# A change to a kernel

A Trainium2 kernel in raw Bass. Each change is traced through the code before it is run; then its result is given, and at the end why.

## The inputs

From the reference program:

~~~python
kernel_name = 'mk_flamingo_gated_d2_seqx_r8_3856e9'
~~~

The reference program's inputs, by name, type and shape:

~~~text
x: float32 [4, 256, 256]
ctx_512: float32 [4, 256, 64]
mask_SxS2_bk1: bool [256, 256]
mask_BxS2_bf0: bool [4, 256]
g_xattn: float32 [2]
g_ffn: float32 [2]
L0_xattn_Wq: float32 [64, 64]
L0_xattn_bq: float32 [64]
L0_xattn_Wk: float32 [64, 64]
L0_xattn_bk: float32 [64]
L0_ffn_router_w: float32 [8, 256]
L0_ffn_shared_gate: float32 [176, 256]
L0_ffn_shared_up: float32 [176, 256]
L0_ffn_shared_down: float32 [256, 176]
L0_ffn_w_gate: float32 [8, 176, 256]
L0_ffn_w_up: float32 [8, 176, 256]
L0_ffn_w_down: float32 [8, 256, 176]
L1_xattn_Wq: float32 [2048, 256]
L1_xattn_w_kc_q: float32 [16, 128, 192]
L1_xattn_w_kc_kv: float32 [16, 128, 64]
L1_xattn_W_qr: float32 [16, 192, 64]
L1_xattn_W_kr: float32 [16, 64, 64]
L1_xattn_Wo: float32 [256, 2048]
L1_ffn_Wr: float32 [256, 8]
L1_ffn_Wg: float32 [8, 256, 256]
L1_ffn_Wu: float32 [8, 256, 256]
L1_ffn_Wd: float32 [8, 256, 256]
~~~

## The kernel

This version passes the check below. Parts that the changes do not touch are left out, as marked.

~~~python
from contextlib import ExitStack
import numpy as np
import concourse.bass as bass
from concourse import mybir
ALU = mybir.AluOpType
ACT = mybir.ActivationFunctionType
F32 = mybir.dt.float32
F32R = mybir.dt.float32r
BF16 = mybir.dt.bfloat16
U8 = mybir.dt.uint8
U32 = mybir.dt.uint32
I32 = mybir.dt.int32
AX = mybir.AxisListType
P = 128
B, S, H = 4, 256, 256
T = S // P
HC = H // P
DC = 64
NE = 8
I0 = 176
J0 = NE * I0 // P
NH = 16
NP = NH // 2
KD, CQ, R = 128, 192, 64
# ... lines 25 to 36 left out
def take(stage, n=1):
    while n != 0:
        if next(stage, "over") == "over":
            assert n is None
            return
        n = n and n - 1
def spread(a, n, b, m):
    for _, s in sorted([((i + 0.5) / n, 0) for i in range(n)] + [((i + 0.5) / m, 1) for i in range(m)]):
# ... lines 45 to 68 stand in the diff
            take(before)
# ... lines 70 to 93 left out
    before, a, heads, w, p, t = a, attn1(B - 1), [ffn1_head(b) for b in range(B)], weights(), plan(), tiles()
# ... lines 95 to 119 left out
    for _ in range(3):
# ... lines 121 to 132 left out
def expert_pieces():
    out = []
    for e in range(NE):
        lo, hi = e * I0, (e + 1) * I0
# ... lines 137 to 140 left out
def flamingo(nc, d, out):
    ctx = ExitStack()
    with ctx:
        def sb(name, shape, dt=F32):
            return ctx.enter_context(nc.sbuf_tensor(name, shape, dt))
        def sem(name):
            return ctx.enter_context(nc.semaphore(name))
        ident = sb("ident", [P, P])
        ident_b = sb("ident_b", [P, P], BF16)
        sel = sb("sel", [P, NH * P], F32R)
# ... lines 151 to 156 left out
        bq0 = sb("bq0", [DC, 1])
        bk0 = sb("bk0", [DC, 1])
        SG = 2 * I0 + NE
        wr1 = sb("wr1", [P, HC, NE])
# ... lines 161 to 167 stand in the diff
        veps = sb("veps", [P, B, T])
# ... lines 169 to 175 stand in the diff
        lgm = sb("lgm", [P, T, NE])
# ... lines 177 to 185 left out
        kv = sb("kv", [P, B * T, DC + 1])
        Kh = sb("Kh", [P, B * S], F32R)
        Kl = sb("Kl", [P, B * S], F32R)
        negm = sb("negm", [P, T, NH])
        negmT = sb("negmT", [P, S], F32R)
        f_d = sb("fold_d", [P, T * H])
# ... lines 192 to 194 left out
        cx = f3A[:, 0:512].rearrange("p (n c) -> p n c", n=B * T)
        cos = f3A[:, 512:640].rearrange("p (t c) -> p t c", t=T)
        sin = f3A[:, 640:768].rearrange("p (t c) -> p t c", t=T)
        accs = f3A[:, 768:1280]
# ... lines 199 to 204 left out
        first = sb("first", [P, 2, NE])
# ... lines 206 to 219 left out
        ranked = sb("ranked", [P, NS * T, 2, NE])
# ... lines 221 to 234 stand in the diff
        NXIN = 4
# ... lines 236 to 238 left out
        def passing(name, shape, dt=F32):
            return layer1.enter_context(nc.sbuf_tensor(name, shape, dt))
# ... lines 241 to 244 left out
        Mq = passing("Mq", [P, 2, HC, NH * DC], F32R)
        w_sgu = passing("w_sgu", [P, HC, SG])
        w_sd = passing("w_sd", [P, 2, H])
        NW, ND = HC * NE * I0, len(PIECES) * H
        late = passing("late", [P, 2 * NW + ND], BF16)
        wg0, wu0 = (late[:, n * NW:(n + 1) * NW].rearrange("p (c n) -> p c n", c=HC) for n in range(2))
        wd0 = late[:, 2 * NW:].rearrange("p (n h) -> p n h", h=H)
        late32 = late[:, :].bitcast(F32)
        mask_add = late32[:, NW:NW + 2048].rearrange("p (n t s) -> p n t s", n=B, t=T)
# ... lines 254 to 263 left out
        cxT = early[0:DC, 0:1024]
        qkT = early[0:DC, 1024:2048].rearrange("p (n a s) -> p n a s", n=2, a=2)
        mask_u8 = early[:, 2048:2048 + 384].bitcast(U8)
        mask_s = mask_u8[:, 0:512].rearrange("p (t s) -> p t s", t=T)
        mask_k = mask_u8[:, 512:1536].rearrange("p (b s) -> p b s", b=B)
# ... lines 269 to 280 stand in the diff
        gv = sb("gv", [P, 2, H])
# ... lines 282 to 296 left out
        bank = [ctx.enter_context(nc.psum_tensor(f"bank{i}", [P, 512], F32)) for i in range(8)]
        def rows(bk):
# ... lines 299 to 306 stand in the diff
        ld_ga = [sem(f"ld_ga_{n}") for n in range(NGA)]
        zeroed = sem("zeroed")
        stored_a = sem("stored_a")
        scattered = sem("scattered")
        y_out = [sem(f"y_out_{n}") for n in range(2)]
        stored = sem("stored")
        S_ = {}
        for n in ("neg_half_set mask_f mask_sum var_eps rstd_ready "
                  "rope_step kT_ready k_hi k_split stats_done fx_ready f0_ready f2_ready f3_ready zero_set perm_set qk_sb qk_ready s0_ready "
# ... lines 316 to 322 stand in the diff
            S_[n] = sem(n)
        cnt = {}
        def done(ins, name, k=1):
            cnt[name] = cnt.get(name, 0) + k
            ins.then_inc(S_[name], k)
        def own(eng, name):
            eng.wait_ge(S_[name], cnt[name])
        def loaded(eng, *names):
            for n in names:
                eng.wait_ge(ld[n], n_ld[n])
        block = ctx.enter_context(nc.Block())
        def load(eng, dst, src, name):
            n_ld[name] += 16
            eng.dma_start(dst, src).then_inc(ld[name], 16)
        FILLS0 = J0 + NE
        def wait_fill0(pe, b, i):
            n = b * FILLS0 + i - 2
            if n >= 0:
                pb, k = divmod(n, FILLS0)
                if k < J0:
                    pe.wait_ge(S_["gu_sb"], pb * J0 + k + 1)
                else:
                    pe.wait_ge(S_["de_sb"], pb * NE + k - J0 + 1)
# ... lines 346 to 377 left out
        def ctx_left(eng, n):
# ... lines 379 to 384 stand in the diff
            return bank[i % 2]
# ... lines 386 to 393 left out
        def w1_free(eng, e):
            if e < 5:
                eng.wait_ge(S_["w_used"], 8 * B)
# ... lines 397 to 407 left out
        def _(sp):
# ... lines 409 to 414 left out
            for b in range(B):
# ... lines 416 to 442 stand in the diff
            load(sp, starts[:], d["starts"], "sort")
            load(sp, first[:], d["first"], "sort")
            sp.wait_ge(S_["zero_set"], 1)
            sp.dma_start(xs.rearrange("(n p) h -> p n h", p=P), zero[:, None, :].to_broadcast([P, SORTED, H])).then_inc(zeroed, 16)
# ... lines 447 to 482 left out
        def _(pool):
# ... lines 484 to 486 left out
            load(pool, mask_k.rearrange("p b k -> p (b k)"), d["mask_k"].to_broadcast([P, B * S]), "mask")
            done(pool.memset(neg_half[:], -0.5), "neg_half_set")
# ... lines 489 to 494 stand in the diff
            done(pool.tensor_scalar(veps[:], mv[:, :, :, 1], EPS, None, ALU.add), "var_eps")
            own(pool, "var_eps")
            done(pool.tensor_tensor(rstd[:].rearrange("p b t -> p (b t)"), veps[:].rearrange("p b t -> p (b t)"),
                                    neg_half[:], ALU.pow), "rstd_ready")
# ... lines 499 to 506 stand in the diff
                own(pool, "rstd_ready")
                done(pool.tensor_scalar(veps[:, b], mv[:, b, :, 1], EPS, None, ALU.add), "var_eps")
# ... lines 509 to 525 left out
            def gather():
                for par in range(2):
                    pool.wait_ge(y_out[par], 16 * ((SORTED + 1 - par) // 2))
# ... lines 529 to 539 left out
            def store(b):
                pool.wait_ge(S_["acc_ready"], 2 * T * (b + 1))
# ... lines 542 to 547 stand in the diff
                cv, rv, kvv = (w.rearrange("p (b t) c -> p b t c", b=B) for w in (cx, rot, kv[:]))
                done(pool.memset(kv[:, :, DC:DC + 1], 1.0), "rope_step")
                done(pool.tensor_tensor(rv[:, :, :, 0:h2], cv[:, :, :, h2:DC], tab(sin, 0, h2), ALU.mult), "rope_step")
                done(pool.tensor_tensor(rv[:, :, :, h2:DC], cv[:, :, :, 0:h2], tab(sin, h2, h2), ALU.mult), "rope_step")
# ... lines 552 to 562 stand in the diff
                if b:
                    own(pool, "cT_lo")
                own(pool, "rstd_ready")
                for n in range(4):
                    pool.wait_ge(S_["q_full"], 4 * b + n + 1)
                    for par in range(2):
# ... lines 569 to 571 left out
                        lo = slice(DC * (1 - par), DC * (1 - par) + DC)
# ... lines 573 to 579 left out
            for n, b in enumerate(LN_ORDER):
                if n in X2 and b:
# ... lines 582 to 595 stand in the diff
                    done(pool.tensor_copy(perm_c[:], xin[:, 0].rearrange("p (a s) -> p a s", a=2)), "perm_set")
# ... lines 597 to 610 left out
                if n == B - 2:
                    pool.wait_ge(S_["s0_masked"], 2 * B)
# ... lines 613 to 615 left out
        def _(act):
            def attn0():
# ... lines 618 to 621 left out
                for b in range(B):
                    act.wait_ge(S_["max0"], b + 1)
# ... lines 624 to 642 stand in the diff
                done(act.activation(flat(fT[:, 0]), bank[0][:], ACT.Copy), "fT0_sb")
# ... lines 644 to 651 left out
                done(act.activation(el[:], lgm[:], ACT.Exp), "router_exp")
                yield
# ... lines 654 to 659 stand in the diff
                if b == 0:
# ... lines 661 to 663 left out
                if b >= 1:
                    act.wait_ge(S_["he_ready"], J0 * b)
                for j in range(J0):
                    act.wait_ge(S_["gu_ready"], b * J0 + j + 1)
# ... lines 668 to 674 left out
                for n in range(8):
                    m = 8 * b + n
                    act.wait_ge(S_["d_ready"], m + 1)
                    if m >= 2:
                        act.wait_ge(S_["cde_ready"], 2 * (m - 1))
# ... lines 680 to 684 left out
            def keys():
                yield
# ... lines 687 to 726 stand in the diff
                act.wait_ge(S_["fT2_ready"], b + 1)
# ... lines 728 to 731 left out
                for n in range(4):
# ... lines 733 to 735 left out
                    for par in range(2):
                        half = slice(DC * par, DC * par + DC)
                        done(act.activation(flat(Qs[half, par, 2 * n:2 * n + 2]), bank1(b, FILL_Q + n)[half, :], ACT.Copy), "q_hi")
                    if b < B - 1:
                        done(act.activation(wait_full(act, b, n), bank1(b, FILL_Q + n)[:], ACT.Copy), "q_full")
# ... lines 741 to 743 left out
                act.wait_ge(S_["mT_ready"], b + 1)
# ... lines 745 to 751 stand in the diff
                        act.wait_ge(S_["sT_ready"], n + 1)
# ... lines 753 to 755 left out
                    if h >= 7 and (h - 7) % 4 == 0:
# ... lines 757 to 761 left out
                        if b < B - 1:
                            done(act.activation(wait_full(act, b, 4 + k), bank_c(b)[:], ACT.Copy), "cT_full")
# ... lines 764 to 767 left out
            def ffn1_head(b):
# ... lines 769 to 772 left out
                else:
                    act.wait_ge(S_["w_used"], 8 * B)
# ... lines 775 to 826 left out
        def _(pe):
            def transpose_f(bk, rows_f, ready):
                for c in range(HC):
                    for t in range(T):
                        ins = pe.transpose(bk[:, c * S + t * P:c * S + (t + 1) * P], rows_f[:, t, c * P:(c + 1) * P], ident[:])
                done(ins, ready)
# ... lines 833 to 842 stand in the diff
                    if b + 1 < B:
                        project(b + 1)
                    pe.wait_ge(S_["qk_sb"], 2 * (b + 1))
# ... lines 846 to 852 stand in the diff
                yield
            def ffn0(b):
                yield
# ... lines 856 to 862 stand in the diff
# ... lines 863 to 865 left out
# ... lines 866 to 872 stand in the diff
# ... lines 873 to 883 left out
                for t in range(T):
                    ins = pe.transpose(bank[0][0:I0 - P, S + t * P:S + (t + 1) * P], hs[:, t, P:I0], ident[:])
                done(ins, "hsT_ready")
# ... lines 887 to 896 stand in the diff
# ... lines 897 to 899 left out
                def weigh(n):
# ... lines 901 to 905 left out
                    pe.wait_ge(S_["cde_ready"], 2 * (m + 1))
# ... lines 907 to 911 left out
                pe.wait_ge(S_["act_const"], 4)
                pe.wait_ge(S_["hsT_sb"], 2 * (b + 1))
                pe.wait_ge(S_["he_ready"], J0 * (b + 1))
                for n in range(8):
                    t, q = n // 4, n % 4
                    bk = wait_fill0(pe, b, J0 + n)
# ... lines 918 to 930 left out
# ... lines 931 to 983 stand in the diff
            def output(b, t, pr):
                if (t, pr) == (0, 0):
                    pe.wait_ge(S_["cT_lo"], 4 * (b + 1))
                    pe.wait_ge(S_["ctx_ready"], NP * (b + 1))
# ... lines 988 to 992 left out
            def attn1(b):
                kb = slice(b * S, (b + 1) * S)
# ... lines 995 to 1003 stand in the diff
                pe.wait_ge(S_["f2_lo"], b + 1)
                for n in range(4):
                    bk = wait_fill1(pe, b, FILL_Q + n)
                    for j in range(2):
                        pr = 2 * n + j
# ... lines 1009 to 1014 left out
                for h in range(NH):
                    par, pr = h % 2, h // 2
                    bk = wait_fill1(pe, b, FILL_S + h)
                    pe.wait_ge(S_["q_split"], 8 * b + 2 * (pr // 2 + 1))
# ... lines 1019 to 1027 left out
                if b:
                    pe.wait_ge(S_["ctx_ready"], NP * b)
# ... lines 1030 to 1033 left out
                def scores_T(h):
                    par, pr = h % 2, h // 2
# ... lines 1036 to 1062 left out
                def turn_ctx(k):
                    pe.wait_ge(S_["ctx_ready"], NP * b + 2 * k + 2)
# ... lines 1065 to 1072 left out
                    for j in range(2):
                        for t in range(T):
                            pr = 2 * k + j
# ... lines 1076 to 1092 left out
            def ffn1_head(b):
# ... lines 1094 to 1101 left out
                else:
                    pe.wait_ge(S_["ctx_ready"], NP * B)
# ... lines 1104 to 1133 left out
            def tiles():
                more = []
                def turn_x(i):
# ... lines 1137 to 1139 left out
                    elif i == 1:
                        pe.wait_ge(S_["de_sb"], NE * B)
# ... lines 1142 to 1146 left out
                def read_table():
                    pe.wait_ge(S_["table_ready"], 1)
                    _, vs = nc.values_load_multi_w_load_instructions(
# ... lines 1150 to 1162 left out
                def gate_up(i):
# ... lines 1164 to 1168 left out
                    if i == 0:
                        pe.wait_ge(S_["de_sb"], NE * B)
                    elif i == 1:
                        pe.wait_ge(S_["y_sum"], B)
# ... lines 1173 to 1215 left out
        def _(dve):
# ... lines 1217 to 1225 left out
            def ln_apply(b, rows_f, sig):
                for t in range(T):
                    done(dve.tensor_scalar(rows_f[:, t], x[:, b, t], mv[:, b, t, 0:1], rstd[:, b, t:t + 1],
                                           ALU.subtract, ALU.mult), sig)
# ... lines 1230 to 1236 left out
            def attn0():
                def qk(b):
# ... lines 1239 to 1260 stand in the diff
                    dve.wait_ge(S_["act_const"], 1)
                    done(dve.reciprocal(small[:, k, 2], small[:, k, 1]), "attn0_step")
# ... lines 1263 to 1348 left out
            def ffn0(b):
# ... lines 1350 to 1355 left out
                if b:
                    dve.wait_ge(S_["gu_ready"], J0 * b)
# ... lines 1358 to 1371 left out
                for j in range(J0):
                    dve.wait_ge(S_["eg_ready"], J0 * b + j + 1)
                    with nc.allow_low_precision(reason="the reference rounds each step of this sigmoid to bfloat16"):
                        done(dve.reciprocal(eg[:, j], eg[:, j]), "e1")
                    if b and j == 0:
                        dve.wait_ge(S_["d_ready"], NE * b)
# ... lines 1378 to 1385 left out
                for n in range(8):
# ... lines 1387 to 1389 left out
                    dve.wait_ge(S_["de_sb"], m + 1)
                    if m >= 2:
                        dve.wait_ge(S_["w_used"], m - 1)
# ... lines 1393 to 1397 left out
                dve.wait_ge(S_["w_used"], 8 * (b + 1))
                done(dve.tensor_tensor(f[:, 0], rows(bank[3]), f[:, 0], ALU.add), "y_sum")
# ... lines 1400 to 1404 left out
            def keys():
                yield
# ... lines 1407 to 1417 stand in the diff
                done(dve.scalar_tensor_tensor(x[:, b], rows(bank[4]), tgate[:, 1:2], x[:, b], ALU.mult, ALU.add), "x3_ready")
                own(dve, "x3_ready")
                later_norm(b)
            def attn1(b):
# ... lines 1422 to 1428 left out
                for n in range(4):
# ... lines 1430 to 1432 left out
                    for par in range(2 if b == B - 1 else 0):
                        hi = slice(DC * par, DC * par + DC)
                        lo = slice(DC * (1 - par), DC * (1 - par) + DC)
# ... lines 1436 to 1454 left out
                for h in range(NH + 4):
                    if h >= 3 and h % 2 and h <= NH + 1:
                        pr = (h - 3) // 2
                        m = NP * b + pr
                        dve.wait_ge(S_["pv_ready"], 2 * (m + 1))
# ... lines 1460 to 1466 stand in the diff
                        done(dve.tensor_tensor(ctxn[:, :, 2 * pr:2 * pr + 2].rearrange("p t a d -> p a t d"), o[:, :, :, 0:DC],
                                               rden[:, m % 2, :, :, None].to_broadcast([P, 2, T, DC]), ALU.mult), "ctx_ready")
# ... lines 1469 to 1535 left out
            def tiles():
# ... lines 1537 to 1541 left out
                def add(n):
# ... lines 1543 to 1599 left out
def down_pieces(w_down):
    rows = w_down.transpose(0, 2, 1).reshape(J0, P, H)
    out = np.zeros((len(PIECES), P, H), w_down.dtype)
    for n, (_, j, lo, hi) in enumerate(PIECES):
        out[n, lo:hi] = rows[j, lo:hi]
    return out
def kernel(**inputs):
# ... lines 1607 to 1610 left out
    arrays = {
# ... lines 1612 to 1616 left out
        "sgT": i["L0_ffn_shared_gate"].T, "suT": i["L0_ffn_shared_up"].T, "rwT": i["L0_ffn_router_w"].T,
# ... lines 1618 to 1629 stand in the diff
        "first": np.broadcast_to(P * np.stack([np.arange(NE, dtype=np.float32), NE - 1 - np.arange(NE, dtype=np.float32)]), (P, 2, NE)),
# ... lines 1631 to 1639 left out
~~~

## The check

Each version is built for the chip and then run in the instruction-level simulator with its race detector on. The run must end, and the outputs must be finite and agree with the reference within bounds. A version can fail by a data race, a semaphore race, a deadlock, NaN or inf, wrong values, a read of memory that it has not written, or a refusal by the build. The simulator fills memory that was never written with NaN and refuses most reads of bytes that still belong to an earlier tile. The race detector takes semaphore waits and drains, with what follows from them, as order. Queue order serves between TensorE's matmuls and transposes, except in the row-tile case below; on another engine it does not order a compute instruction's write after an earlier compute instruction's read, whatever the distance. It also counts as data races, when nothing orders them, two engines on one PSUM bank and 32-partition quadrant, reads included; two matmuls from different row tiles of one tiling mode into one bank and quadrant; and two Pool instructions in which different Q7 cores both read or both write the same 16 partitions, the cores being counted from each operand's start partition. A wait on an engine's compute instruction covers its earlier compute instructions. Most reads of SBUF or PSUM bytes last written under another tensor's name are refused, padding included.

## Change 1, to the kernel above

~~~diff
--- before.py
+++ after.py
@@ -45,24 +45,23 @@
         take((a, b)[s])
 def run_all(attn0, fold, keys, ffn0, attn1, ffn1_head, weights, plan, tiles):
     scores, fo, f, ks, a = attn0(), fold(), ffn0(0), keys(), None
+    take(scores, 2)
+    take(f)
     take(scores)
-    take(fo)
-    take(scores, 2)
+    take(f)
     take(fo)
     take(scores)
     take(f)
-    take(fo)
-    take(ks, 2)
     take(scores)
     take(f)
+    take(fo)
+    take(f)
+    take(fo)
+    spread(f, J0 + 1, fo, 6)
+    take(fo, 2)
     take(ks, None)
-    take(fo)
-    take(f, 3)
-    for n in (3, 3, 2, 2):
-        take(f, n)
-        take(fo)
-    spread(f, J0 + 1 - 10, fo, 4)
-    take(f, NE + 2)
+    spread(f, NE + 2, fo, 4)
+    take(fo, None)
     for b in range(B - 1):
         before, a = a, attn1(b)
         if before:
@@ -161,7 +160,8 @@
         Go = sb("Go", [P, 2, NP, H], F32R)
         probs = sb("probs", [P, 3 * T * S])
         pT = probs[:, :].rearrange("p (n t s) -> p n t s", n=3, t=T)
-        a_kkv = probs[:, 0:NH * DC].rearrange("p (h d) -> p h d", h=NH)
+        ea_s = [probs[:, n * 512:(n + 1) * 512] for n in range(2)]
+        eb_s = [probs[:, 1024 + n * H:1024 + (n + 1) * H] for n in range(2)]
         x = sb("x", [P, B, T, H])
         stats = sb("stats", [P, T, 6])
         mv = sb("mv", [P, B, T, 2])
@@ -169,7 +169,6 @@
         rstd = sb("rstd", [P, B, T])
         f = sb("f", [P, 2, T, H])
         fT = sb("fT", [P, 2, HC, S])
-        sc = fT[:].rearrange("p n c s -> p n (c s)").rearrange("p n (t s) -> p n t s", t=T)
         fTb = sb("fTb", [P, HC, S], BF16)
         small = sb("small", [P, 2, 4, T])
         lg = sb("lg", [P, T, NE])
@@ -221,14 +220,17 @@
         owner = sb("owner", [1, MORE])
         w_at = sb("w_at", [1, 16], I32)
         fold_space = ExitStack()
-        big = fold_space.enter_context(nc.sbuf_tensor("big", [P, 3 * NH * H], F32))
-        a_wq = big[:, 0:4096].rearrange("p (h c) -> p h c", h=NH)
-        a_wo = big[:, 4096:8192].rearrange("p (h c) -> p h c", h=NH)
-        a_kq0 = big[:, 8192:10240].rearrange("p (h k) -> p h k", h=NH)
-        a_kq1 = big[0:R, 10240:12288].rearrange("p (h k) -> p h k", h=NH)
-        mid = fold_space.enter_context(nc.sbuf_tensor("mid", [P, NH // 2 * (CQ + DC)], F32))
-        a_qr = [mid[R * g:R * g + R, 0:NH // 2 * CQ].rearrange("p (h q) -> p h q", h=NH // 2) for g in range(2)]
-        a_kr = [mid[R * g:R * g + R, NH // 2 * CQ:NH // 2 * (CQ + DC)].rearrange("p (h q) -> p h q", h=NH // 2) for g in range(2)]
+        def folding(name, shape):
+            return fold_space.enter_context(nc.sbuf_tensor(name, shape, F32))
+        w_q = folding("w_q", [P, NH, H])
+        w_o = folding("w_o", [P, NH, H])
+        w_kq = folding("w_kq", [P, NH, CQ])
+        w_qra = folding("w_qra", [P, NH, R])
+        w_qrb = folding("w_qrb", [P, NP, R])
+        w_kr = folding("w_kr", [P, NP, DC])
+        w_kv = folding("w_kv", [P, NH, DC])
+        f_s = folding("f_s", [P, 2, H])
+        mt_s = folding("mt_s", [P, 2, H])
         fold_space.close()
         NWIN = 4
         w_in = sb("w_in", [P, NWIN, IC * H])
@@ -269,12 +271,10 @@
         ex = passing("ex", [P, 2, T, S])
         egh = passing("egh", [P, 2 * J0 * S], BF16)
         egh32 = egh[:, :].bitcast(F32)
-        fold_t = accs
-        fold_c0, fold_d = probs[:, 1024:1536], f_d[:, :]
-        fold_c1 = [egh32[0:R, NH * P:NH * P + 512], ex[0:R, 0].rearrange("p t s -> p (t s)")]
         eg, he = (egh[:, n * J0 * S:(n + 1) * J0 * S].rearrange("p (j s) -> p j s", j=J0) for n in range(2))
-        sel32 = egh32[:, 0:NH * P]
         rot = accs.rearrange("p (n c) -> p n c", n=B * T)
+        sc = [accs.rearrange("p (t s) -> p t s", t=T), fT[:, 1].rearrange("p c s -> p (c s)").rearrange("p (t s) -> p t s", t=T)]
+        values0 = [f_d[:, :].rearrange("p (t h) -> p t h", t=T), f[:, 1]]
         layer1.close()
         f3s = sb("f3s", [P, 2, HC * S], F32R)
         gt = sb("gt", [P, 2, H])
@@ -299,8 +299,8 @@
             return bk[:].rearrange("p (t h) -> p t h", t=T)
         def flat(ap):
             return ap.rearrange("p a b -> p (a b)")
-        ld = {n: sem("ld_" + n) for n in ("ident", "sel", "x", "cx", "attn0", "mask", "shared", "wg0", "wu0", "wd0",
-                                          "qr_kr", "kq", "wq", "kkv_wo", "ffn1", "sort")}
+        ld = {n: sem("ld_" + n) for n in ("ident", "x", "cx", "attn0", "mask", "shared", "wg0", "wu0", "wd0",
+                                          "qr_kr", "kq_0", "kq_1", "wq_0", "wq_1", "kkv_wo", "ffn1", "sort")}
         n_ld = {n: 0 for n in ld}
         ld_w1 = [sem(f"ld_w1_{n}") for n in range(NWIN)]
         ld_xin = [sem(f"ld_xin_{n}") for n in range(NXIN)]
@@ -316,7 +316,7 @@
                   "s0_masked max0 exp0 attn0_step x1_ready x2_ready x3_ready half_set w1_hi w1_lo "
                   "fT0_ready fT2_ready fT3_ready fT0_sb f2_hi f2_lo q_full cT_full fT3_sb fTb_ready su_ready gu_ready gu_sb eg_exp eg_ready e1 he_ready "
                   "router_step router_sb router_exp th_ready hs_ready hsT_ready hsT_sb "
-                  "d_ready de_sb cde_ready w_used y_sum c_ready d_fold m_fold g_fold c_sb dfold_sb m_sb g_sb m_lo g_lo act_const "
+                  "d_ready de_sb cde_ready w_used y_sum e_fold ea_sb eb_sb f_fold f_sb mt_fold mt_sb m_fold m_hi m_lo g_fold g_hi g_lo act_const "
                   "q_ready q_hi q_split s_ready m_ready mT_ready mT_sb sT_ready p_ready pv_ready ctx_ready pv_step "
                   "cT_ready cT_hi cT_lo o_ready r1_ready chosen_ready rank_ready plan_step slots_ready table_ready wk_ready "
                   "xT_ready xT_hi xT_lo f3_hi f3_lo comb_ready gu1_ready t1_ready v1_ready h1_ready hT1_ready hT1_hi hT1_lo d1_ready y_sb acc_ready sum_ready").split():
@@ -379,6 +379,16 @@
             eng.wait_ge(S_["cT_full" if n <= 4 * (B - 1) else "cT_lo"], n)
         def bank_v(b, pr):
             return bank[(7, 4)[pr % 2 if b < B - 1 else 0]]
+        def bank_s0(b):
+            return bank[(2, 7)[b % 2]]
+        def bank_k(n):
+            return bank[4 + n]
+        def bank_go(n):
+            return bank[(6, 7, 5)[n % 3]]
+        def fold_out():
+            return bank[7][:, 0:H].rearrange("p (c k) -> p c k", c=HC)
+        def m_of(part, pr):
+            return Mq[:, part, :, pr * P:(pr + 1) * P]
         def bank_c(b):
             return bank[0 if b < B - 1 else 4]
         def bank_x(i):
@@ -416,27 +426,27 @@
                 load(sp, x[:, b], xv[:, b], "x")
             load(sp, ident[:], d["ident"], "ident")
             load(sp, ids[:], d["ids"].to_broadcast([P, NE]), "ident")
-            for g in range(2):
-                load(sp, a_qr[g], d["qrT"][8 * g:8 * g + 8].rearrange("h r q -> r h q"), "qr_kr")
-                load(sp, a_kr[g], d["krT"][8 * g:8 * g + 8].rearrange("h r q -> r h q"), "qr_kr")
-            kq = d["kqT"].rearrange("h q k -> q h k")
-            load(sp, a_kq0, kq[0:P], "kq")
-            load(sp, a_kq1, kq[P:CQ], "kq")
-            load(sp, a_wq, d["L1_xattn_Wq"].rearrange("(h k) c -> k h c", k=KD), "wq")
             load(sp, w_sgu[:, :, 0:I0], d["sgT"].rearrange("(c p) n -> p c n", p=P), "shared")
             load(sp, w_sgu[:, :, I0:2 * I0], d["suT"].rearrange("(c p) n -> p c n", p=P), "shared")
             load(sp, w_sgu[:, :, 2 * I0:SG], d["rwT"].rearrange("(c p) n -> p c n", p=P), "shared")
             load(sp, w_sd[:, 0, :], d["sdT"][0:P, :], "shared")
             load(sp, w_sd[0:I0 - P, 1, :], d["sdT"][P:I0, :], "shared")
+            for g in range(2):
+                hs8 = slice(8 * g, 8 * g + 8)
+                load(sp, w_kq[:, hs8], d["kq"][:, hs8], f"kq_{g}")
+                load(sp, w_q[:, hs8], d["wq"][:, hs8], f"wq_{g}")
+                if g == 0:
+                    load(sp, w_qra[:], d["qra"], "qr_kr")
+                    load(sp, w_qrb[:], d["qrb"], "qr_kr")
+                    load(sp, w_kr[:], d["kr"], "qr_kr")
             load(sp, cx, d["ctx_512"].rearrange("b (t p) c -> p (b t) c", p=P), "cx")
             load(sp, cos, d["cos"].rearrange("(t p) c -> p t c", p=P), "cx")
             load(sp, sin, d["sin"].rearrange("(t p) c -> p t c", p=P), "cx")
-            load(sp, sel32, d["sel"], "sel")
-            load(sp, a_kkv, d["L1_xattn_w_kc_kv"].rearrange("h k c -> k h c"), "kkv_wo")
-            load(sp, a_wo, d["woT"].rearrange("(h k) c -> k h c", k=KD), "kkv_wo")
+            load(sp, w_kv[:], d["kkv"], "kkv_wo")
+            load(sp, w_o[:], d["woT"].rearrange("(h k) c -> k h c", k=KD), "kkv_wo")
             load(sp, wr1[:], d["L1_ffn_Wr"].rearrange("(c p) e -> p c e", p=P), "ffn1")
             sp.wait_ge(S_["g_fold"], 4)
-            sp.wait_ge(S_["m_fold"], 4)
+            sp.wait_ge(S_["m_fold"], NP)
             load(sp, xin[:, 0].rearrange("p (a s) -> p a s", a=2), d["perm_c"], "sort")
             load(sp, tri[:], d["tri"], "sort")
             load(sp, steps[:], d["steps"], "sort")
@@ -489,6 +499,8 @@
             loaded(pool, "mask")
             done(pool.tensor_scalar(mask_sf[:], mask_s, MASKED, None, ALU.mult), "mask_f")
             done(pool.tensor_scalar(mask_kf, mask_k, MASKED, None, ALU.mult), "mask_f")
+            load(pool, wg0, d["wg0T"].rearrange("(c p) n -> p c n", p=P), "wg0")
+            load(pool, wu0, d["wu0T"].rearrange("(c p) n -> p c n", p=P), "wu0")
             own(pool, "mask_f")
             own(pool, "neg_half_set")
             pool.wait_ge(S_["stats_done"], 4 * B)
@@ -499,8 +511,6 @@
             for b in range(B):
                 done(pool.tensor_tensor(mask_add[:, b], mask_sf[:],
                                         mask_kf[:, b:b + 1, :].to_broadcast([P, T, S]), ALU.add), "mask_sum")
-            load(pool, wg0, d["wg0T"].rearrange("(c p) n -> p c n", p=P), "wg0")
-            load(pool, wu0, d["wu0T"].rearrange("(c p) n -> p c n", p=P), "wu0")
             def rstd_of(b):
                 n = cnt["rstd_ready"] - 1
                 pool.wait_ge(S_["stats_done"], 4 * B + 4 * (n + 1))
@@ -542,6 +552,7 @@
                 pool.dma_start(out.rearrange("b (t p) h -> p b t h", p=P)[:, b], x[:, b]).then_inc(stored_a, 16)
             def rotate():
                 loaded(pool, "cx")
+                pool.wait_ge(S_["exp0"], 2 * (B - 1))
                 h2 = DC // 2
                 def tab(w, lo, n):
                     return w[:, None, :, lo:lo + n].to_broadcast([P, B, T, n])
@@ -552,11 +563,6 @@
                 done(pool.tensor_tensor(kvv[:, :, :, 0:DC], cv, tab(cos, 0, DC), ALU.mult), "rope_step")
                 own(pool, "rope_step")
                 done(pool.tensor_tensor(kvv[:, :, :, 0:DC], kvv[:, :, :, 0:DC], rv, ALU.add), "rope_step")
-            def m_split(g):
-                for c in range(HC):
-                    pool.wait_ge(S_["m_sb"], 2 * (2 * g + c + 1))
-                    done(pool.tensor_tensor(Mq[:, 1, c, g * 512:(g + 1) * 512], fold_t, Mq[:, 0, c, g * 512:(g + 1) * 512].bitcast(F32),
-                                            ALU.subtract), "m_lo")
             def less(dst, whole, part, sig):
                 done(pool.tensor_tensor(dst, whole, part.bitcast(F32), ALU.subtract), sig)
             def rows_split(b):
@@ -582,14 +588,7 @@
                     ctx_split(b - 1, (0, 1))
                 if n == 1:
                     rotate()
-                    m_split(0)
-                if n == B:
-                    m_split(1)
-                    for k in range(4):
-                        pool.wait_ge(S_["g_sb"], 2 * (k + 1))
-                        done(pool.tensor_tensor(flat(Go[:, 1, 2 * k:2 * k + 2]), fold_t, flat(Go[:, 0, 2 * k:2 * k + 2]).bitcast(F32),
-                                                ALU.subtract), "g_lo")
-                    own(pool, "g_lo")
+                    own(pool, "rope_step")
                     done(pool.memset(zero, 0.0), "zero_set")
                 if n == len(LN_ORDER) - 2:
                     loaded(pool, "sort")
@@ -624,19 +623,17 @@
                     if b >= 2:
                         act.wait_ge(S_["x1_ready"], b - 1)
                     for t in range(T):
-                        done(act.activation(ex[:, b % 2, t], sc[:, b % 2, t], ACT.Exp, bias=small[:, b % 2, 0, t:t + 1],
+                        done(act.activation(ex[:, b % 2, t], sc[b % 2][:, t], ACT.Exp, bias=small[:, b % 2, 0, t:t + 1],
                                             accum_out=small[:, b % 2, 1, t:t + 1]), "exp0")
                     yield
-                loaded(act, "sel")
-                done(act.activation(sel[:], sel32, ACT.Copy), "act_const")
-                done(act.activation(negmT[:], sel32[:, 0:S], ACT.Copy), "act_const")
+                done(act.activation(sel[:].rearrange("p (h k) -> p h k", h=NH), ident[:, 0:NH, None].to_broadcast([P, NH, P]), ACT.Copy),
+                     "act_const")
+                done(act.activation(negmT[:].rearrange("p (h k) -> p h k", h=2), ident[:, 0:2, None].to_broadcast([P, 2, P]), ACT.Copy),
+                     "act_const")
                 yield
             def ffn0(b):
                 yield
                 act.wait_ge(S_["fT0_ready"], b + 1)
-                if b == 0:
-                    act.wait_ge(S_["max0"], B)
-                    own(act, "exp0")
                 if b >= 1:
                     act.wait_ge(S_["su_ready"], 2 * b)
                     act.wait_ge(S_["fTb_ready"], b)
@@ -654,6 +651,8 @@
                 act.wait_ge(S_["hsT_ready"], b + 1)
                 if b >= 1:
                     act.wait_ge(S_["w_used"], 8 * b)
+                else:
+                    act.wait_ge(S_["mask_sum"], B)
                 done(act.activation(hsT[:, 0], bank[0][:, 0:S], ACT.Copy, scale=0.5), "hsT_sb")
                 done(act.activation(hsT[0:I0 - P, 1], bank[0][0:I0 - P, S:2 * S], ACT.Copy, scale=0.5), "hsT_sb")
                 yield
@@ -687,40 +686,33 @@
                 for n in range(2):
                     act.wait_ge(S_["kT_ready"], n + 1)
                     for lo in (0, DC):
-                        done(act.activation(Kh[lo:lo + DC, n * 512:(n + 1) * 512], bank[1 + n][0:DC, :], ACT.Copy), "k_hi")
+                        done(act.activation(Kh[lo:lo + DC, n * 512:(n + 1) * 512], bank_k(n)[0:DC, :], ACT.Copy), "k_hi")
                     yield
             def fold():
-                for g in range(2):
-                    act.wait_ge(S_["c_ready"], g + 1)
-                    if g:
-                        act.wait_ge(S_["x1_ready"], B)
-                    if g:
-                        act.wait_ge(S_["d_fold"], g)
-                    done(act.activation(fold_c0, bank[4][:], ACT.Copy), "c_sb")
-                    done(act.activation(fold_c1[g], bank[5][0:R, :], ACT.Copy), "c_sb")
-                    yield
-                    act.wait_ge(S_["d_fold"], g + 1)
-                    if g:
-                        act.wait_ge(S_["m_fold"], 2 * g)
-                    done(act.activation(fold_d, bank[6][:], ACT.Copy), "dfold_sb")
-                    yield
-                    for c in range(HC):
-                        act.wait_ge(S_["m_fold"], 2 * g + c + 1)
-                        done(act.activation(Mq[:, 0, c, g * 512:(g + 1) * 512], bank[(7, 4)[c]][:], ACT.Copy), "m_sb")
-                        if g + c:
-                            act.wait_ge(S_["m_lo"], 2 * g + c)
-                        else:
-                            act.wait_ge(S_["rope_step"], 5)
-                        done(act.activation(fold_t, bank[(7, 4)[c]][:], ACT.Copy), "m_sb")
-                        yield
+                for s in range(NP + 3):
+                    if s < NP:
+                        act.wait_ge(S_["e_fold"], s + 1)
+                        if s >= 2:
+                            act.wait_ge(S_["f_fold"], s - 1)
+                        done(act.activation(ea_s[s % 2], bank[4][:], ACT.Copy), "ea_sb")
+                        done(act.activation(eb_s[s % 2], bank[5][:, 0:H], ACT.Copy), "eb_sb")
+                    if s >= 3:
+                        act.wait_ge(S_["m_fold"], s - 2)
+                        done(act.activation(m_of(0, s - 3), fold_out(), ACT.Copy), "m_hi")
+                    if 1 <= s < NP + 1:
+                        act.wait_ge(S_["f_fold"], s)
+                        if s >= 3:
+                            act.wait_ge(S_["mt_fold"], s - 2)
+                        done(act.activation(f_s[:, (s - 1) % 2], bank[6][:, 0:H], ACT.Copy), "f_sb")
+                    if 2 <= s < NP + 2:
+                        act.wait_ge(S_["mt_fold"], s - 1)
+                        if s >= 4:
+                            act.wait_ge(S_["m_fold"], s - 3)
+                        done(act.activation(mt_s[:, (s - 2) % 2], bank[7][:, 0:H], ACT.Copy), "mt_sb")
+                    yield
                 for n in range(4):
                     act.wait_ge(S_["g_fold"], n + 1)
-                    done(act.activation(flat(Go[:, 0, 2 * n:2 * n + 2]), bank[5 + n % 3][:], ACT.Copy), "g_sb")
-                    if n:
-                        act.wait_ge(S_["g_lo"], n)
-                    else:
-                        act.wait_ge(S_["m_lo"], 4)
-                    done(act.activation(fold_t, bank[5 + n % 3][:], ACT.Copy), "g_sb")
+                    done(act.activation(flat(Go[:, 0, 2 * n:2 * n + 2]), bank_go(n)[:], ACT.Copy), "g_hi")
                     yield
             def attn1(b):
                 yield
@@ -745,7 +737,7 @@
                 done(act.activation(negmT[0:NH, :], bank[7][0:NH, 0:S], ACT.Copy), "mT_sb")
                 yield
                 if b == 0:
-                    act.wait_ge(S_["g_fold"], 4)
+                    act.wait_ge(S_["f_fold"], NP)
                 for h in range(NH + 4):
                     if h < NH:
                         n = NH * b + h
@@ -833,10 +825,10 @@
             def attn0():
                 loaded(pe, "attn0")
                 def project(b):
-                    if b >= 2:
-                        pe.wait_ge(S_["qk_sb"], 2 * (b - 1))
+                    if b:
+                        pe.wait_ge(S_["qk_sb"], 2 * b)
                     for a, w in enumerate((wq0, wk0)):
-                        ins = pe.matmul(bank[b % 2][0:DC, a * S:(a + 1) * S], w[:], cxT[:, b * S:(b + 1) * S], start=True, stop=True)
+                        ins = pe.matmul(bank[1][0:DC, a * S:(a + 1) * S], w[:], cxT[:, b * S:(b + 1) * S], start=True, stop=True)
                     done(ins, "qk_ready")
                 project(0)
                 for b in range(B):
@@ -846,7 +838,7 @@
                     if b >= 2:
                         pe.wait_ge(S_["s0_masked"], 2 * (b - 2) + 1)
                     for t in range(T):
-                        ins = pe.matmul(bank[2 + b % 2][:, t * S:(t + 1) * S], qkT[:, b % 2, 0, t * P:(t + 1) * P], qkT[:, b % 2, 1],
+                        ins = pe.matmul(bank_s0(b)[:, t * S:(t + 1) * S], qkT[:, b % 2, 0, t * P:(t + 1) * P], qkT[:, b % 2, 1],
                                         start=True, stop=True)
                     done(ins, "s0_ready")
                     yield
@@ -856,7 +848,6 @@
                 pe.wait_ge(S_["f0_ready"], 2 * (b + 1))
                 if b == 0:
                     loaded(pe, "ident")
-                    pe.wait_ge(S_["qk_sb"], 2 * B)
                 else:
                     pe.wait_ge(S_["hsT_sb"], 2 * b)
                     if b >= 2:
@@ -866,7 +857,6 @@
                 pe.wait_ge(S_["fT0_sb"], b + 1)
                 if b == 0:
                     loaded(pe, "shared")
-                    pe.wait_ge(S_["s0_masked"], 2 * B - 1)
                 else:
                     pe.wait_ge(S_["y_sum"], b)
                     if b >= 2:
@@ -887,10 +877,12 @@
                 yield
                 pe.wait_ge(S_["fTb_ready"], b + 1)
                 loaded(pe, "wg0", "wu0")
-                if b == 0:
-                    pe.wait_ge(S_["k_split"], 4)
                 for j in range(J0):
                     bk = wait_fill0(pe, b, j)
+                    if b == 0 and j == 0:
+                        pe.wait_ge(S_["qk_sb"], 2 * B)
+                    if b == 0 and j == 1:
+                        pe.wait_ge(S_["s0_masked"], 2 * (B - 2) + 1)
                     for a, w in enumerate((wg0, wu0)):
                         for c in range(HC):
                             ins = pe.matmul(bk[:, a * S:(a + 1) * S], w[:, c, j * P:(j + 1) * P], fTb[:, c],
@@ -931,53 +923,73 @@
             def keys():
                 yield
                 pe.wait_ge(S_["rope_step"], 5)
+                pe.wait_ge(S_["eb_sb"], NP)
                 for n in range(2):
                     for k in range(4):
-                        ins = pe.transpose(bank[1 + n][0:DC, k * P:(k + 1) * P], kv[:, 4 * n + k, 0:DC], ident[:])
+                        ins = pe.transpose(bank_k(n)[0:DC, k * P:(k + 1) * P], kv[:, 4 * n + k, 0:DC], ident[:])
                     done(ins, "kT_ready")
                     yield
             def fold():
-                for g in range(2):
-                    if g:
-                        pe.wait_ge(S_["m_sb"], 4 * g)
-                        pe.wait_ge(S_["c_sb"], 2 * g)
-                    loaded(pe, "qr_kr")
-                    for k in range(8):
-                        pe.matmul(bank[4][:, k * DC:(k + 1) * DC], a_qr[g][:, k, 0:P], a_kr[g][:, k], start=True, stop=True)
-                        ins = pe.matmul(bank[5][0:R, k * DC:(k + 1) * DC], a_qr[g][:, k, P:CQ], a_kr[g][:, k], start=True, stop=True)
-                    done(ins, "c_ready")
-                    yield
-                    loaded(pe, "kq")
-                    pe.wait_ge(S_["c_sb"], 2 * (g + 1))
-                    if g:
-                        pe.wait_ge(S_["dfold_sb"], g)
-                    for k in range(8):
-                        h = 8 * g + k
-                        o = bank[6][:, k * DC:(k + 1) * DC]
-                        pe.matmul(o, a_kq0[:, h], fold_c0[:, k * DC:(k + 1) * DC], start=True, stop=False)
-                        ins = pe.matmul(o, a_kq1[:, h], fold_c1[g][:, k * DC:(k + 1) * DC], start=False, stop=True)
-                    done(ins, "d_fold")
-                    yield
-                    loaded(pe, "wq")
-                    pe.wait_ge(S_["dfold_sb"], g + 1)
-                    if g:
-                        pe.wait_ge(S_["m_sb"], 4 * g)
+                def both(first):
+                    return ((first + par, slice(DC * par, DC * par + DC)) for par in range(2))
+                def of_q(p):
+                    if p % 4 == 0:
+                        loaded(pe, f"kq_{p // 4}", f"wq_{p // 4}")
+                    if p:
+                        pe.wait_ge(S_["eb_sb"], p)
+                    for h, half in both(2 * p):
+                        pe.matmul(bank[4][:, (h % 2) * H:(h % 2 + 1) * H], w_kq[:, h, 0:P], w_q[:, h], start=True, stop=True)
+                    for h, half in both(2 * p):
+                        ins = pe.matmul(bank[5][half, 0:H], w_kq[:, h, P:CQ], w_q[:, h], start=True, stop=True)
+                    done(ins, "e_fold")
+                def of_r(p):
+                    if p == 0:
+                        loaded(pe, "qr_kr")
+                    pe.wait_ge(S_["eb_sb"], p + 1)
+                    if p:
+                        pe.wait_ge(S_["f_sb"], p)
+                    for h, half in both(2 * p):
+                        pe.matmul(bank[6][half, 0:H], w_qra[:, h], ea_s[p % 2][:, (h % 2) * H:(h % 2 + 1) * H], start=True, stop=False)
+                        ins = pe.matmul(bank[6][half, 0:H], w_qrb[half, p], eb_s[p % 2][half], start=False, stop=True)
+                    done(ins, "f_fold")
+                def of_d(p):
+                    pe.wait_ge(S_["f_sb"], p + 1)
+                    if p == 0:
+                        pe.wait_ge(S_["s0_masked"], 2 * B - 1)
+                    else:
+                        pe.wait_ge(S_["m_lo"], p)
+                    for h, half in both(2 * p):
+                        ins = pe.matmul(bank[7][half, 0:H], w_kr[half, p], f_s[half, p % 2], start=True, stop=True)
+                    done(ins, "mt_fold")
+                def turn(p):
+                    pe.wait_ge(S_["mt_sb"], p + 1)
                     for c in range(HC):
-                        for k in range(8):
-                            ins = pe.matmul(bank[(7, 4)[c]][:, k * DC:(k + 1) * DC], a_wq[:, 8 * g + k, c * P:(c + 1) * P],
-                                            fold_d[:, k * DC:(k + 1) * DC], start=True, stop=True)
-                        done(ins, "m_fold")
-                        yield
+                        ins = pe.transpose(bank[7][:, c * P:(c + 1) * P], mt_s[:, p % 2, c * P:(c + 1) * P], ident[:])
+                    done(ins, "m_fold")
+                for s in range(NP + 3):
+                    if s < NP:
+                        of_q(s)
+                    if s >= 3:
+                        turn(s - 3)
+                    if 1 <= s < NP + 1:
+                        of_r(s - 1)
+                    if 2 <= s < NP + 2:
+                        of_d(s - 2)
+                    yield
                 loaded(pe, "kkv_wo")
-                pe.wait_ge(S_["m_sb"], 6)
-                pe.wait_ge(S_["dfold_sb"], 2)
                 for n in range(4):
-                    if n == 3:
-                        pe.wait_ge(S_["g_sb"], 2)
+                    if n == 0:
+                        pe.wait_ge(S_["f_sb"], NP)
+                    elif n == 1:
+                        pe.wait_ge(S_["m_lo"], NP)
+                    elif n == 2:
+                        pe.wait_ge(S_["k_split"], 4)
+                    elif n == 3:
+                        pe.wait_ge(S_["g_lo"], 1)
                     for j in range(2):
                         for par in range(2):
                             h = 2 * (2 * n + j) + par
-                            ins = pe.matmul(bank[5 + n % 3][par * DC:(par + 1) * DC, j * H:(j + 1) * H], a_kkv[:, h], a_wo[:, h],
+                            ins = pe.matmul(bank_go(n)[par * DC:(par + 1) * DC, j * H:(j + 1) * H], w_kv[:, h], w_o[:, h],
                                             start=True, stop=True)
                     done(ins, "g_fold")
                     yield
@@ -995,9 +1007,7 @@
                 yield
                 pe.wait_ge(S_["f2_ready"], 2 * (b + 1))
                 if b == 0:
-                    pe.wait_ge(S_["m_sb"], 8)
-                    pe.wait_ge(S_["g_sb"], 8)
-                    pe.wait_ge(S_["m_lo"], 4)
+                    pe.wait_ge(S_["m_lo"], NP)
                     pe.wait_ge(S_["g_lo"], 4)
                 transpose_f(wait_fill1(pe, b, 0), f[:, 1], "fT2_ready")
                 yield
@@ -1239,22 +1249,22 @@
                     dve.wait_ge(S_["qk_ready"], b + 1)
                     if b >= 2:
                         dve.wait_ge(S_["s0_ready"], b - 1)
-                    done(dve.tensor_scalar(qkT[:, b % 2, 0], bank[b % 2][0:DC, 0:S], bq0[:], float(DC) ** -0.5, ALU.add, ALU.mult), "qk_sb")
-                    done(dve.tensor_scalar(qkT[:, b % 2, 1], bank[b % 2][0:DC, S:2 * S], bk0[:], None, ALU.add), "qk_sb")
+                    done(dve.tensor_scalar(qkT[:, b % 2, 0], bank[1][0:DC, 0:S], bq0[:], float(DC) ** -0.5, ALU.add, ALU.mult), "qk_sb")
+                    done(dve.tensor_scalar(qkT[:, b % 2, 1], bank[1][0:DC, S:2 * S], bk0[:], None, ALU.add), "qk_sb")
                 def scores(b):
                     if b >= 2:
                         dve.wait_ge(S_["exp0"], 2 * (b - 1))
                     if b == 0:
                         dve.wait_ge(S_["rstd_ready"], 1)
-                    ln_apply(b, f[:, b % 2], "fx_ready")
+                    ln_apply(b, values0[b % 2], "fx_ready")
                     own(dve, "fx_ready")
                     dve.wait_ge(S_["s0_ready"], b + 1)
-                    done(dve.tensor_tensor(sc[:, b % 2], rows(bank[2 + b % 2]), f[:, b % 2], ALU.mult), "s0_masked")
+                    done(dve.tensor_tensor(sc[b % 2], rows(bank_s0(b)), values0[b % 2], ALU.mult), "s0_masked")
                     own(dve, "s0_masked")
                     dve.wait_ge(S_["mask_sum"], b + 1)
-                    done(dve.tensor_tensor(sc[:, b % 2], sc[:, b % 2], mask_add[:, b], ALU.add), "s0_masked")
+                    done(dve.tensor_tensor(sc[b % 2], sc[b % 2], mask_add[:, b], ALU.add), "s0_masked")
                     own(dve, "s0_masked")
-                    done(dve.tensor_reduce(small[:, b % 2, 0], sc[:, b % 2], AX.X, ALU.max, negate=True), "max0")
+                    done(dve.tensor_reduce(small[:, b % 2, 0], sc[b % 2], AX.X, ALU.max, negate=True), "max0")
                 def add(b):
                     k = b % 2
                     dve.wait_ge(S_["exp0"], 2 * (b + 1))
@@ -1407,11 +1417,19 @@
                 for n in range(2):
                     dve.wait_ge(S_["k_hi"], 2 * n + 2)
                     for lo in (0, DC):
-                        done(dve.tensor_tensor(Kl[lo:lo + DC, n * 512:(n + 1) * 512], bank[1 + n][0:DC, :],
+                        done(dve.tensor_tensor(Kl[lo:lo + DC, n * 512:(n + 1) * 512], bank_k(n)[0:DC, :],
                                                Kh[0:DC, n * 512:(n + 1) * 512].bitcast(F32), ALU.subtract), "k_split")
                     yield
             def fold():
-                for _ in range(12):
+                for s in range(NP + 3):
+                    if s >= 3:
+                        dve.wait_ge(S_["m_hi"], s - 2)
+                        done(dve.tensor_tensor(m_of(1, s - 3), fold_out(), m_of(0, s - 3).bitcast(F32), ALU.subtract), "m_lo")
+                    yield
+                for n in range(4):
+                    dve.wait_ge(S_["g_hi"], n + 1)
+                    done(dve.tensor_tensor(flat(Go[:, 1, 2 * n:2 * n + 2]), bank_go(n)[:], flat(Go[:, 0, 2 * n:2 * n + 2]).bitcast(F32),
+                                           ALU.subtract), "g_lo")
                     yield
             def add_output(b):
                 dve.wait_ge(S_["o_ready"], b + 1)
@@ -1460,7 +1478,7 @@
                         if b and pr == 0:
                             dve.wait_ge(S_["cT_ready"], 4 * b)
                         if b == 0 and pr == 0:
-                            dve.wait_ge(S_["c_ready"], 2)
+                            dve.wait_ge(S_["g_fold"], 4)
                         o = bank_v(b, pr)[:, 0:4 * (DC + 1)].rearrange("p (a t c) -> p a t c", a=2, t=T)
                         done(dve.reciprocal(rden[:, m % 2], o[:, :, :, DC]), "pv_step")
                         own(dve, "pv_step")
@@ -1618,12 +1636,13 @@
         "sdT": i["L0_ffn_shared_down"].T,
         "wg0T": i["L0_ffn_w_gate"].reshape(NE * I0, H).T, "wu0T": i["L0_ffn_w_up"].reshape(NE * I0, H).T,
         "wd0T": down_pieces(i["L0_ffn_w_down"]),
-        "L1_xattn_Wq": i["L1_xattn_Wq"], "kqT": i["L1_xattn_w_kc_q"].transpose(0, 2, 1),
-        "qrT": i["L1_xattn_W_qr"].transpose(0, 2, 1), "krT": i["L1_xattn_W_kr"].transpose(0, 2, 1),
-        "L1_xattn_w_kc_kv": i["L1_xattn_w_kc_kv"], "woT": i["L1_xattn_Wo"].T,
+        "wq": i["L1_xattn_Wq"].reshape(NH, KD, H).transpose(1, 0, 2), "kq": i["L1_xattn_w_kc_q"].transpose(1, 0, 2),
+        "qra": i["L1_xattn_W_qr"][:, 0:P].transpose(1, 0, 2),
+        "qrb": i["L1_xattn_W_qr"][:, P:CQ].reshape(NP, 2, R, R).transpose(1, 2, 0, 3).reshape(P, NP, R),
+        "kr": i["L1_xattn_W_kr"].reshape(NP, 2, DC, R).transpose(1, 3, 0, 2).reshape(P, NP, DC),
+        "kkv": i["L1_xattn_w_kc_kv"].transpose(1, 0, 2), "woT": i["L1_xattn_Wo"].T,
         "L1_ffn_Wr": i["L1_ffn_Wr"], "L1_ffn_Wg": i["L1_ffn_Wg"], "L1_ffn_Wu": i["L1_ffn_Wu"], "L1_ffn_Wd": i["L1_ffn_Wd"],
         "ident": np.eye(P, dtype=np.float32), "ids": np.arange(NE, dtype=np.float32)[None], "cos": cos, "sin": sin,
-        "sel": np.repeat(np.eye(P, NH, dtype=np.float32), P, axis=1),
         "tri": np.broadcast_to(P * np.tril(np.ones((NE, NE), np.float32), -1), (P, NE, NE)),
         "steps": np.broadcast_to(P * np.arange(1, 2 * NS, dtype=np.float32), (P, 2 * NS - 1)),
         "starts": np.broadcast_to(P * np.arange(MORE, dtype=np.float32), (P, MORE)),
~~~

### Trace

1. Hunks in order.
- `run_all`: new interleave; `ffn0(0)` starts inside `attn0`, `fold` has more steps.
- `probs`: `a_kkv` out; `ea_s`, `eb_s` in. `sc` leaves `fT`, becomes `[accs, fT[:,1]]`; `values0 = [f_d, f[:,1]]`.
- `fold_space`: `big`/`mid` become `w_q, w_o, w_kq, w_qra, w_qrb, w_kr, w_kv, f_s, mt_s`.
- Semaphores renamed; `bank_s0` (2, 7), `bank_k` (4, 5), `bank_go` (6, 7, 5, 6), `fold_out` = bank 7.
- SP: new loads; wait `m_fold >= NP`.
- Pool: `wg0`/`wu0` loads earlier; `rotate` waits `exp0`; `m_split` and `g_lo` removed; `zero` memset moves to n == 1.
- ACT: `sel`, `negmT` from `ident`; new `fold`; waits removed in `ffn0`.
- PE: `project` always bank 1; new `fold` (`of_q, of_r, of_d, turn`); `keys` waits `eb_sb`.
- DVE: `m_lo`, `g_lo` now here; new `sc`, `values0`.
- Host arrays re-laid out.

2. Yield counts. `fold` yields NP+3+4 = 15 times. Takes: 1, 1, spread 6, take 2, spread 4 = 14, then `None`. Consistent. After 10 takes s = 0..9 have run; `keys` needs `eb_sb >= 8`, given at s = 7. No deadlock there. `scores`: 2+1+1+1 = 5, as in the old 1+2+1+1.

3. Space. Old: `big` 12288 + `mid` 2048 = 14336 floats. New: 4096+4096+3072+1024+512+512+1024+512+512 = 15360 floats, 4 KiB more. The region is reused after `close()` by later tensors, and the lines giving the total are left out; no sum can be formed.

4. Bank 1 in `project`. `project(b+1)` waits `qk_sb >= 2(b+1)`: both DVE reads of batch b. DVE reads after `qk_ready >= b+1`. The first expert fill waits `qk_sb >= 2*B` at j == 0. Closed.

5. Bank 7 and 2 for scores. b = 2 writes bank 2 after `s0_masked >= 1`; b = 3 writes bank 7 after `s0_masked >= 3`, the read of b = 1. `of_d(0)` waits `s0_masked >= 7`, the read of b = 3. Expert fill j == 1 waits `>= 5`, the last read of bank 2. Each count lands on the PSUM-reading instruction.

6. Banks 4 and 5 in `of_q`. `of_q(p)` waits `eb_sb >= p`, which covers the earlier `ea_sb` on ACT. Bank 5 matmuls: `w_kq[:, h, P:CQ]` is [128, 64], full rows, outputs on partitions 0-63 and 64-127: different quadrants. ACT rewrites `ea_s[s%2]` after `f_fold >= s-1`, the end of `of_r(s-2)`. Closed.

7. Bank 6 in `of_r`. p = 0, h = 0, `half` = 0:64.
- First: `w_qra[:, 0]` is [128 rows, 64 columns], output `bank[6][0:64, 0:256]`, `start=True`. Tile 128 x 64.
- Second: `w_qrb[0:64, 0]` is [64, 64], `eb_s[0][0:64]`, same output. Tile 64 x 64, row 0.
- h = 1: the first is again 128 rows into 64:128; the second is `w_qrb[64:128]`, row tile 64, output 64:128.
Do two row tiles of one tiling mode hit one bank and quadrant? In 64 x 64 mode, row tile 0 writes only quadrants 0-1 and row tile 64 only quadrants 2-3, on every p. The 128-row matmul is another mode. The Trainium skill, "PSUM — Partial Sum Buffer", states that a first matmul clears written-bits only on the quadrants it writes, so the h = 1 group leaves the h = 0 group's bits alone, and that group is complete anyway. `of_r(p)` waits `f_sb >= p` for the bank's reader.

8. Bank 7 in `of_d`/`turn`. Per step s: `turn(s-3)` precedes `of_d(s-2)`. s = 2: `of_d(0)`; ACT copies to `mt_s[:,0]` after `mt_fold >= 1`. s = 3: `turn(0)` waits `mt_sb >= 1`; ACT `m_hi` after `m_fold >= 1`; DVE `m_lo` after `m_hi >= 1`; `of_d(1)` waits `m_lo >= 1`. ACT and DVE never overlap on bank 7. In ACT order `m_hi` precedes `f_sb(s)`, which needs `of_r(s-1)`, issued before `of_d`: no cycle. `of_d` rows: half 0 to quadrants 0-1, half 64 to quadrants 2-3, as in step 7. Last: `turn(7)` at s = 10, `m_lo` = 8. `f_s` slot rewrite waits `mt_fold >= s-2`, `mt_s` waits `m_fold >= s-3`; both match the reader two steps back.

9. `g_fold`. n = 0 bank 6 waits `f_sb >= 8`; n = 1 bank 7 waits `m_lo >= 8`; n = 2 bank 5 waits `k_split >= 4`; n = 3 bank 6 waits `g_lo >= 1`, which follows `g_hi`. Bank 4 from `keys` is read until `k_split` 2, covered through `g_lo >= 4` in `attn1(0)`.

10. Layout of `Mq`. `fold_out` is [h-col, c, 128]; `mt_s` partitions hold two heads of 64, so the transpose gives columns `pr*P:(pr+1)*P`. This matches `m_of`. `qrb` reshape puts (par, q) on partitions, `kr` puts (par, r): they match `eb_s[half]` and `f_s[half]`.

11. `accs` as `sc[0]` and `rot`. The last ACT read is b = 2, `exp0` = 6; `rotate` waits `2*(B-1)` = 6. DVE's reads precede through `max0`. Closed.

12. The reader of `values0`. `scores` now writes the normed rows to `f_d` and `f[:,1]`. `add(b)` shows no edit in its printed lines; whether it reads `f[:, k]` lies in left-out lines. Also unseen: the first write of `f[:,0]` by `ffn0`.

13. `ident` on ACT. `loaded(act, "sel")` is removed, and the two copies now read `ident[:, 0:NH, None]` and `ident[:, 0:2, None]`. Who orders the DMA `load(sp, ident[:], ...)` before them? No `loaded(act, "ident")` is added. The two old copies read only `sel32`; the head of ACT `attn0` is left out. Transitive route: order is `take(scores,2)`, `take(f)`, `take(scores)`, `take(f)`. The second `take(f)` runs PE `loaded(pe, "ident")`, then `fT0_ready`, which ACT waits on in the same segment. The `act_const` copies sit in the fifth `scores` segment, after b = 0..3 and after that segment. Closed by `act.wait_ge(S_["fT0_ready"], b + 1)`.

14. `zero` memset on Pool. Old place: n == B, after `own(pool, "g_lo")`; new place: n == 1, after `own(pool, "rope_step")`. The two waits cover readers of `accs` (`fold_t` before, `rot` now); the definition of `zero` is left out.

15. Earlier `wg0`/`wu0` loads. `late32[:, NW:NW+2048]` with NW = 2816 starts at bf16 element 5632 = 2·NW, inside `wd0`, not `wg0`/`wu0`. The loads do not touch `mask_add`. The new `mask_sum >= B` wait guards `hsT`.

16. Neighbours on DVE. `scores(b)` for b >= 2 rewrites `values0[b%2]` with `ln_apply`, whose earlier reader was DVE's `s0_masked`, followed by `own`. `sc[b%2]` waits `exp0 >= 2(b-1)`. ACT's `fT[:,0]` write no longer meets `sc`, so the removed `max0`/`exp0` waits are spare. The Kl subtract keeps one SBUF input.

17. `probs` as `pT`. ACT waits `f_fold >= NP` before writing it; the old load of `a_kkv` is gone. The SP load into `xin` waits `g_fold >= 4` and `m_fold >= 8`, the last reads of `w_o` and `mt_s`.

18. Weighing. Every printed wait lands on its reader, and no cycle appeared. Open items are the extra 4 KiB and the unseen users of `f`, `zero`, bank 2 and `w_in`. The riskiest new access is `of_d` rewriting bank 7, closed by `pe.wait_ge(S_["m_lo"], p)`. The forecast is a pass, with a race in unseen lines next most likely.

Verdict before the run: it passes the check (chance of passing: 50 in 100).

### Result

The version passed the check. It also gave the right result on a Trainium2 chip.

## Why change 1 passed

A near version failed with a data race:

~~~text
PsumBankConflict: PSUM bank conflict (core 0): Activation READ(bank5) and the earlier PE WRITE(bank5) both use PSUM bank 5, partitions 0-31, and nothing orders them: the earlier instruction is PE instruction #33 and engine Activation is only synchronized with PE instructions through #32.
Prior Instruction I-1901 :  PE Matmult wait:S[eb_sb]>=1 out=[dt.float32@bank5_set+256:[[512, 64], [1, 256]]] in=[dt.float32@probs_set:[[1536, 128], [1, 256]], dt.float32@w_qra_set:[[1024, 128], [1, 64]]] start_tensor_calc=True stop_tensor_calc=False tile_size=(128, 64) tile_position=(0, 0) 
[cut]
~~~

From that version to this one (the hunks that bear on the fault; 4 others are left out):

~~~diff
--- before.py
+++ after.py
@@ -695,23 +695,23 @@
                         if s >= 2:
                             act.wait_ge(S_["f_fold"], s - 1)
-                        done(act.activation(ea_s[s % 2], bank_ea(s)[:], ACT.Copy), "ea_sb")
+                        done(act.activation(ea_s[s % 2], bank[4][:], ACT.Copy), "ea_sb")
                         done(act.activation(eb_s[s % 2], bank[5][:, 0:H], ACT.Copy), "eb_sb")
+                    if s >= 3:
+                        act.wait_ge(S_["m_fold"], s - 2)
+                        done(act.activation(m_of(0, s - 3), fold_out(), ACT.Copy), "m_hi")
                     if 1 <= s < NP + 1:
                         act.wait_ge(S_["f_fold"], s)
                         if s >= 3:
                             act.wait_ge(S_["mt_fold"], s - 2)
-                        done(act.activation(f_s[:, (s - 1) % 2], bank[5][:, H:2 * H], ACT.Copy), "f_sb")
+                        done(act.activation(f_s[:, (s - 1) % 2], bank[6][:, 0:H], ACT.Copy), "f_sb")
                     if 2 <= s < NP + 2:
                         act.wait_ge(S_["mt_fold"], s - 1)
                         if s >= 4:
                             act.wait_ge(S_["m_fold"], s - 3)
-                        done(act.activation(mt_s[:, (s - 2) % 2], bank[6][:, 0:H], ACT.Copy), "mt_sb")
-                    if s >= 3:
-                        act.wait_ge(S_["m_fold"], s - 2)
-                        done(act.activation(m_of(0, s - 3), fold_out(), ACT.Copy), "m_hi")
+                        done(act.activation(mt_s[:, (s - 2) % 2], bank[7][:, 0:H], ACT.Copy), "mt_sb")
                     yield
                 for n in range(4):
                     act.wait_ge(S_["g_fold"], n + 1)
-                    done(act.activation(flat(Go[:, 0, 2 * n:2 * n + 2]), bank[5 + n % 3][:], ACT.Copy), "g_hi")
+                    done(act.activation(flat(Go[:, 0, 2 * n:2 * n + 2]), bank_go(n)[:], ACT.Copy), "g_hi")
                     yield
             def attn1(b):
@@ -936,12 +936,8 @@
                     if p % 4 == 0:
                         loaded(pe, f"kq_{p // 4}", f"wq_{p // 4}")
-                    if p >= 2:
-                        pe.wait_ge(S_["ea_sb"], p - 1)
-                    elif p == 1:
-                        pe.wait_ge(S_["s0_masked"], 2 * B - 1)
                     if p:
                         pe.wait_ge(S_["eb_sb"], p)
                     for h, half in both(2 * p):
-                        pe.matmul(bank_ea(p)[:, (h % 2) * H:(h % 2 + 1) * H], w_kq[:, h, 0:P], w_q[:, h], start=True, stop=True)
+                        pe.matmul(bank[4][:, (h % 2) * H:(h % 2 + 1) * H], w_kq[:, h, 0:P], w_q[:, h], start=True, stop=True)
                     for h, half in both(2 * p):
                         ins = pe.matmul(bank[5][half, 0:H], w_kq[:, h, P:CQ], w_q[:, h], start=True, stop=True)
@@ -954,34 +950,36 @@
                         pe.wait_ge(S_["f_sb"], p)
                     for h, half in both(2 * p):
-                        pe.matmul(bank[5][half, H:2 * H], w_qra[:, h], ea_s[p % 2][:, (h % 2) * H:(h % 2 + 1) * H], start=True, stop=False)
-                        ins = pe.matmul(bank[5][half, H:2 * H], w_qrb[half, p], eb_s[p % 2][half], start=False, stop=True)
+                        pe.matmul(bank[6][half, 0:H], w_qra[:, h], ea_s[p % 2][:, (h % 2) * H:(h % 2 + 1) * H], start=True, stop=False)
+                        ins = pe.matmul(bank[6][half, 0:H], w_qrb[half, p], eb_s[p % 2][half], start=False, stop=True)
                     done(ins, "f_fold")
                 def of_d(p):
                     pe.wait_ge(S_["f_sb"], p + 1)
-                    if p:
-                        pe.wait_ge(S_["mt_sb"], p)
+                    if p == 0:
+                        pe.wait_ge(S_["s0_masked"], 2 * B - 1)
+                    else:
+                        pe.wait_ge(S_["m_lo"], p)
                     for h, half in both(2 * p):
-                        ins = pe.matmul(bank[6][half, 0:H], w_kr[half, p], f_s[half, p % 2], start=True, stop=True)
+                        ins = pe.matmul(bank[7][half, 0:H], w_kr[half, p], f_s[half, p % 2], start=True, stop=True)
                     done(ins, "mt_fold")
                 def turn(p):
                     pe.wait_ge(S_["mt_sb"], p + 1)
-                    if p:
-                        pe.wait_ge(S_["m_lo"], p)
                     for c in range(HC):
-                        ins = pe.transpose(bank[6][:, H + c * P:H + (c + 1) * P], mt_s[:, p % 2, c * P:(c + 1) * P], ident[:])
+                        ins = pe.transpose(bank[7][:, c * P:(c + 1) * P], mt_s[:, p % 2, c * P:(c + 1) * P], ident[:])
                     done(ins, "m_fold")
                 for s in range(NP + 3):
                     if s < NP:
                         of_q(s)
+                    if s >= 3:
+                        turn(s - 3)
                     if 1 <= s < NP + 1:
                         of_r(s - 1)
                     if 2 <= s < NP + 2:
                         of_d(s - 2)
-                    if s >= 3:
-                        turn(s - 3)
                     yield
                 loaded(pe, "kkv_wo")
                 for n in range(4):
-                    if n == 1:
+                    if n == 0:
+                        pe.wait_ge(S_["f_sb"], NP)
+                    elif n == 1:
                         pe.wait_ge(S_["m_lo"], NP)
                     elif n == 2:
~~~

The fold's PSUM banks were the weak place: each stage is written by PE and read by ACT while PE runs on to the next stage. The Trainium skill, "PSUM — Partial Sum Buffer", gives the rule: two engines on one bank and quadrant collide even on disjoint columns, so the guard goes by bank, not by address.

The near version had `of_r` write `bank[5][half, H:2 * H]` beside the `of_q` result in `bank[5][half, 0:H]`. At s = 1 PE runs `of_q(1)`, then `of_r(0)`, which waits for `eb_sb >= 1`, ACT's copy of s = 0. The message names that matmul: `wait:S[eb_sb]>=1`, output `bank5_set+256`, operand `w_qra_set`. The ACT read is cut from the message; it is likely the s = 1 copy `act.activation(eb_s[s % 2], bank[5][:, 0:H], ACT.Copy)`, which waits for `e_fold >= 2`, the end of `of_q(1)`. Nothing orders it against the next PE instruction, #33.

Here `of_r` writes `bank[6][half, 0:H]`. In the fold loop bank 5 then has one writer, `of_q(p)`, held by `pe.wait_ge(S_["eb_sb"], p)`. Bank 6 is held by `pe.wait_ge(S_["f_sb"], p)`. `of_d` and `turn` share bank 7 in strict turns: `turn(p)` waits `mt_sb >= p + 1`, and `of_d(p)` waits `m_lo >= p`, after ACT's and DVE's reads.

The trace in hindsight. Steps 6 to 8 decided it: each fold bank's rewrite was matched to its last reader.

Step 2 miscounted. "Takes: 1, 1, spread 6, take 2, spread 4 = 14" omits one `take(fo)`: there are three, so 1+1+1+6+2+4 = 15. "After 10 takes s = 0..9 have run" is 11 takes, s = 0..10, before `keys`; `eb_sb >= 8` is still met.

Resting on left-out lines or a guess: steps 4 and 5 (the banks `wait_fill0` returns), 12, 13 (the `fT0_ready` increment), 14 (`zero`), 15 (what `hsT` overlaps), 16 (what `add` reads). The result settles that the extra 4 KiB fits and that the detector found no race at those places.

To carry over. When a change packs two pipeline stages into one PSUM bank on different columns, list every PE write and ACT or DVE read of that bank and quadrant per loop step, and check that each write waits for the latest read of the bank, not just the read of its own input.
